# A change to a kernel

A Trainium2 kernel in raw Bass. Each change is traced through the code before it is run; then its result is given, and at the end why.

## The inputs

From the reference program:

~~~python
kernel_name = 'mk_adj_preln_d4_adj_r2_d4a346'
~~~

The reference program's inputs, by name, type and shape:

~~~text
x: float32 [4096, 128]
adj: float32 [4096, 4096]
L0_gnn_weight: float32 [128, 128]
L0_gnn_bias: float32 [128]
L1_gnn_weight: float32 [256, 128]
L2_gnn_W: float32 [128, 128]
L3_gnn_W1: float32 [128, 128]
L3_gnn_b1: float32 [128]
L3_gnn_W2: float32 [128, 128]
L3_gnn_b2: float32 [128]
~~~

## The kernel

This version passes the check below. Parts that the changes do not touch are left out, as marked.

~~~python
import numpy as np
import concourse.bass as bass
from concourse import mybir
from contextlib import ExitStack
F32, BF16, F8, I32, U32 = (mybir.dt.float32, mybir.dt.bfloat16, mybir.dt.float8e4, mybir.dt.int32,
                           mybir.dt.uint32)
F32R = mybir.dt.float32r
ALU = mybir.AluOpType
ACT = mybir.ActivationFunctionType
AX = mybir.AxisListType.X
ts, ds = bass.ts, bass.ds
P = 128
G = 4
# ... lines 14 to 19 left out
TOP = 4
LIST = 16
MAIN = 5
# ... lines 23 to 36 left out
def program(nc, x, adj, w0, b0, w1, w2, w31, b31, w32, b32, out):
    N, F = x.shape
    NT = N // P
    NG = NT // G
    FE = F + 1
# ... lines 42 to 44 left out
    with ctx:
        def sb(name, shape, dt):
            return ctx.enter_context(nc.sbuf_tensor(name, shape, dt))
        def sem(name):
            return ctx.enter_context(nc.semaphore(name))
# ... lines 50 to 56 stand in the diff
        ring3 = sb("adj_ring", [P, RING - 1, G, G * P], F32R)
        sb("ring_end", [P, (NT * FW * 2 - (RING - 1) * G * G * P * 4) // 4], F32)
        partsA = spare[:, :].rearrange("p (t w) -> p t w", t=NT)
        partsB = sb("partsB", [P, NT, FW], BF16)
        side = sb("side", [P, NT, F], F32)
        with ExitStack() as shared:
            rows = shared.enter_context(nc.sbuf_tensor("rows", [P, 2, N], F32))
        over_sel = rows[:, 0, 0:NT * P // 2].bitcast(BF16).rearrange("p (t s) -> p t s", t=NT)
        over_rows = rows[:, 1, :].rearrange("p (t f) -> p t f", t=NT)
        halves = sb("layer_halves", [P, NT, 2, F], F32R)
        rec = (side[:, :, :].rearrange("p t f -> p (t f)")[:, 0:NT * (OVER + 1)].bitcast(BF16)
               .rearrange("p (t k w) -> p t k w", t=NT, k=2))
        panel = sb("panel", [P, G, NT, P], F8)
        first = sb("first", [P, 2, NT, P], F8)
        wide = sb("wide", [P, NT, F], F32)
        zT = wide[:, :, :].rearrange("p t f -> p (t f)")
# ... lines 73 to 79 stand in the diff
                gath[:, 1, 2 * MAIN + FIRSTS + 1:3 * MAIN + FIRSTS + 1, :]]
        running = gath[:, 0, MAIN:MAIN + FIRSTS, :].rearrange("p (a q) f -> p a (q f)", a=2)
        firsts_all = gath[:, 1, MAIN:MAIN + G, :].rearrange("p q f -> p (q f)")
        ring1 = sb("adj_ring_last", [P, G, G * P], F32R)
        wideT = sb("product_turned", [P, 2, G * P], F32)
        sb("gath_end", [P, 2 * (LIST + 8) * F - (G + 2) * G * P], F32)
        gsc = sb("gsc", [P, G, FE], F32)
        rem = sb("rem", [P, G, FE], F32)
        agg = sb("agg", [P, G, FE], F32)
        xg = sb("xg", [P, G, F], F32)
        hn = sb("hn", [P, G, F], F32)
        hT = sb("hT", [P, G * P], F32)
# ... lines 92 to 96 left out
        W = {k: sb(k, [P, F], F32) for k in ("W0", "W1a", "W1b", "W2", "W31", "W32")}
# ... lines 98 to 112 left out
        rest = sb("rest", [P, NT * 7], F32)
        rest2 = sb("rest2", [P, NT * 7], F32)
# ... lines 115 to 117 left out
        IDX = sb("IDX", [P, NT, LIST], I32)
# ... lines 119 to 155 left out
        at = 4 * P + 4 * G * F
        TI, S = (spare[:, at + k * 2 * NT * TOP:at + (k + 1) * 2 * NT * TOP].bitcast(dt)
                     .rearrange("p (t k) -> p t k", k=TOP) for k, dt in ((0, I32), (1, F32)))
        at += 6 * NT * TOP
        top_v, top_i = (spare[:, at + k * 16 * G:at + (k + 1) * 16 * G].bitcast(dt)
                        .rearrange("p (q k) -> p q k", k=8) for k, dt in ((0, F32), (1, U32)))
        zs = spare[:, 0:4 * P].bitcast(F32).rearrange("p (r c) -> p r c", r=2)
        fin = spare[:, 4 * P:4 * P + 4 * G * F].bitcast(F32).rearrange("p (r q f) -> p r q f", r=2, q=G)
        D2INV = sb("D2INV", [P, NT], F32)
# ... lines 165 to 170 stand in the diff
        bank = [ctx.enter_context(nc.psum_tensor(f"bank{i}", [P, 512], F32)) for i in range(8)]
        psT, psW = bank[6], bank[7]
        pool_bank = [bank[0], bank[1], bank[4], bank[5]]
        psV = psT
        tri_bank = [bank[2], bank[3]]
# ... lines 176 to 178 left out
        sq_junk = bank[4][:, :].rearrange("p (q f) -> p q f", q=G)
# ... lines 180 to 187 left out
        s_x = sem("x_group_ready")
# ... lines 189 to 196 left out
        s_side = sem("side_ready")
        s_gsc = sem("operand_ready")
# ... lines 199 to 212 left out
        s_sum = sem("layer_product_taken")
# ... lines 214 to 228 left out
        s_gen_used = sem("general_chunk_used")
        s_gen = sem("general_chain")
        s_load = [sem(f"panel_loaded{i}") for i in range(G)]
        s_tri = sem("first_codes_in_psum")
        s_first = sem("first_chunk_ready")
        s_fp = sem("first_features_in_psum")
# ... lines 235 to 241 stand in the diff
        s_firsts_all = sem("firsts_of_group_ready")
        s_turned = sem("firsts_turned")
# ... lines 244 to 280 left out
        s_key = sem("keys_in_psum")
        s_keyrow = sem("key_chunk_ready")
        s_keyused = sem("key_row_used")
        s_top = sem("top_chain")
        s_topi = sem("top_lists_ready")
# ... lines 286 to 293 left out
        s_g2 = sem("last_features_stored")
        s_fin = sem("output_ready")
        s_out = [sem(f"output_stored{i}") for i in range(2)]
        s_last = sem("last_chain")
        waited = {k: sem(f"{k}_has_waited") for k in ("pe", "act", "dve", "pool")}
        block = ctx.enter_context(nc.Block())
        class Count:
            def __init__(self, base):
                self.base, self.k = base, 0
            def up(self):
                self.k += 1
                return self.base + self.k
# ... lines 306 to 337 left out
        def grp(t, g):
            return t[:, ds(g * G, G)]
        def turns(eng, body, first=0):
            body(first, True)
            with eng.Fori(first + 1, NG) as g:
                body(g, False)
        @block.sync
        def _(sp):
# ... lines 346 to 368 left out
            def turn(g, peeled):
                for q in range(G):
                    load_rows(g, q, peeled)
                    if not (peeled and q == 0):
                        if q:
                            store_panel(g, q - 1)
                        else:
                            store_panel(g - 1, G - 1)
# ... lines 377 to 394 left out
            with sp.If(short > 0):
                with sp.Fori(0, NT) as t:
                    with sp.Fori(0, N // 64) as c:
                        m = t * (N // 64) + c
                        sp.wait_ge(s_gen_used, m + 1)
                        sp.dma_start(general_mask[:, :], adj[ts(t, P), ts(c, 64)]).then_inc(s_gen_m, 16)
# ... lines 401 to 403 left out
            def load_overflow(g):
                sp.wait_ge(s_over_stored, 16 * (g + 1))
# ... lines 406 to 408 left out
            with sp.Fori(1, NG) as g:
                for c in range(NG):
                    sp.wait_ge(s_tri, NT * (g - 1) + BPB * (c + 1))
                    load_piece(g, c)
                load_overflow(g - 1)
            for ps in range(1, 4):
                if ps == 3:
                    for c in range(NG):
                        sp.wait_ge(s_lprod, (2 * NG - 1) * G + c // 2 + 1)
                        load_piece(0, c)
                    for g, c in FIRST_PAIR:
                        wait_widened(sp, g, c)
                        load_piece(g + 1, c) if g == 0 else load_piece(2, c)
                    with sp.Fori(3, NG) as g:
                        for c in range(NG):
                            wait_widened(sp, g - 1, c)
                            load_piece(g, c)
                def turn(g, peeled):
                    for q in range(G):
                        if peeled and ps == 1:
                            sp.wait_ge(s_tri, NT * (NG - 1) + 2 * BPB * (q + 1))
                        elif peeled and ps == 3:
                            wait_widened(sp, NG - 1, 2 * q)
                            wait_widened(sp, NG - 1, 2 * q + 1)
                        else:
                            sp.wait_ge(s_lprod, (g + (ps - 1) * NG) * G + q - G + 1)
# ... lines 435 to 441 stand in the diff
            pe.wait_ge(s_const, 8)
            pe.wait_ge(s_w0, 16)
            def aux_transposes(s, g, to=psT):
                pe.wait_ge(s_norm, g + s * NG + 1)
                if s:
                    pe.wait_ge(s_side, 1 + (g if s == 1 else NG if s == 2 else g + NG))
                for q in range(G):
                    i = pe.transpose(to[:, q * P:(q + 1) * P], hn[:, q, :], ident[:, :])
                i.then_inc(s_hTp, 1)
            def aux_products(s, g, to=(psW, psV)):
                pe.wait_ge(s_hT, g + s * NG + 1)
                pe.wait_ge(s_gsc, g + SPLIT_OF_PREP[s] * NG + 1)
# ... lines 454 to 475 left out
            def product_chunk(g, q, c, wait_parts):
                t = g * G + q
                if wait_parts:
                    pe.wait_ge(s_parts, c + 1)
                    if c == 3:
                        pe.wait_ge(s_gsc, NG + 1)
# ... lines 482 to 496 left out
            def turn(g, peeled):
                for q in range(1 if peeled else 0, G):
                    before = (g, q - 1) if q else (g - 1, G - 1)
                    for c in range(NT // BPB):
                        if c % 2 == 0:
                            transposes(g, q, c // 2)
                        product_chunk(*before, c, peeled and q == 1)
# ... lines 504 to 590 left out
            def product(u, g, q, ps, j0=0, j1=NT):
                if j0 == 0:
                    pe.wait_ge(s_load[q], 16 * (g + (ps - 1) * NG + 1))
                    pe.wait_ge(s_sum, (g + (ps - 1) * NG) * G + q + 1)
                    pe.sem_inc(waited["pe"], 1)
                i = blocks(u, q, j0, j1)
                if j1 == NT:
                    i.then_inc(s_lprod, 1)
# ... lines 599 to 686 left out
            pe.wait_ge(s_sum, 2 * NT + 4)
# ... lines 688 to 693 left out
            def keys(g, first_tile=False):
                for q in range(G):
                    t = g * G + q
                    pe.wait_ge(s_zs, t + 1)
                    for c in range(8):
# ... lines 699 to 706 left out
                        o = bank[c]
                        pe.matmul(o[:, :], zs[:, q % 2, :], zT[:, c * 512:(c + 1) * 512], start=True, stop=False)
                        pe.matmul(o[:, :], ones3[:, :], SQT[:, c * 512:(c + 1) * 512], start=False, stop=True
                                  ).then_inc(s_key, 1)
            keys(0, True)
            with pe.Fori(1, NG) as g:
# ... lines 713 to 721 stand in the diff
            for s, k in ((s_panel, 2), (s_first, 2), (s_side, 1), (s_keyrow, 8), (s_main_clear, G)):
                act.sem_inc(s, k)
            def std_of(s, g):
# ... lines 725 to 727 left out
            def hT_of(s, g, of=psT):
                act.wait_ge(s_hTp, g + s * NG + 1)
                act.activation(hT[:, :], of[:, :], ACT.Relu).then_inc(s_hT, 1)
            def side_of(s, g, of=psV):
                act.wait_ge(s_hw, g + s * NG + 1)
                act.copy(grp(side, g), of[:, :].rearrange("p (q f) -> p q f", q=G)).then_inc(s_side, 1)
            def part0(u, g):
                act.wait_ge(s_gsc, g + u * NG + 2)
                act.copy(part(u, g, 0), gsc[:, :, :]).then_inc(s_p0, 1)
# ... lines 737 to 739 left out
            def split(u, g):
                part0(u, g)
                part1(u, g)
# ... lines 743 to 748 left out
            def evac_chunk(t, q, c):
                act.wait_ge(s_tr, 4 * t + c + 1)
                act.sem_inc(waited["act"], 1)
# ... lines 752 to 778 left out
            def turn(g, peeled):
                for q in range(G):
                    if not (peeled and q == 0):
                        evac_panel(g, q, peeled)
                    if q == 1 and not peeled:
                        feat_store(g - 1)
                        part0(1, g - 1)
                    if q == 3 and not peeled:
                        part1(1, g - 1)
# ... lines 788 to 866 left out
            def turn(g, peeled):
                if not peeled:
                    after(3, 2, g - 1, ball_in)
                std_of(2, g)
# ... lines 871 to 888 left out
            def take_wide(g, r, first_pair=False):
                if not first_pair:
# ... lines 891 to 896 stand in the diff
            def turn(g, peeled):
                if not peeled:
# ... lines 899 to 904 stand in the diff
            with act.Fori(1, NG - 1) as g:
                turn(g, False)
            widen(0, 0, True)
            widen(0, 2, True)
            widen(0, 3, True)
# ... lines 910 to 915 stand in the diff
            ball_ln(NG - 1)
            widen(1, 2)
# ... lines 918 to 921 left out
            widen(1, 6)
            hT_of(3, NG - 1)
# ... lines 924 to 929 stand in the diff
            take_wide(1, 1, True)
            def z_out(g):
                act.wait_ge(s_zTp, g + 1)
                act.copy(zT[:, ds(g * G * P, G * P)], psT[:, :]).then_inc(s_zT, 1)
                act.wait_ge(s_sqTp, g + 1)
                act.copy(SQT[0:3, ds(g * G * P, G * P)], psW[0:3, :].bitcast(BF16)[:, 0:G * P]).then_inc(s_sqT, 1)
            def wide_turn(g, r, second=False, last=False):
# ... lines 937 to 953 left out
            wide_turn(NG - 1, 1, last=True)
# ... lines 955 to 959 left out
                act.activation(simil[:, :, :], dist[:, :, :], ACT.Exp, scale=-0.5).then_inc(s_exp, 1)
            def second_std(g):
# ... lines 962 to 970 stand in the diff
            def turn(g, peeled, second_group=False, last=False):
                for q in range(G):
                    t = g * G + q
                    if not (last and q == G - 1):
                        if not (peeled and q == 0):
                            act.wait_ge(s_key, 8 * t)
                        act.copy(zs[:, (q + 1) % 2, :], zT[:, ts(t + 1, P)]).then_inc(s_zs, 1)
                    act.wait_ge(s_keyused, t + 1)
                    for c in range(8):
                        if peeled and q == 0 and c == 6:
                            z_out(NG - 1)
                        act.wait_ge(s_key, 8 * t + c + 1)
                        act.copy(rows[:, q % 2, c * 512:(c + 1) * 512], bank[c][:, :]).then_inc(s_keyrow, 1)
                    if not peeled:
                        if q == 1:
                            similarities(g - 1)
                            if not second_group:
                                last_operand(g - 2)
                        if q == 2 and not second_group:
                            part1(5, g - 2)
                        if q == (2 if last else 3):
                            second_std(g - 1)
# ... lines 993 to 1003 left out
            act.wait_ge(s_g2, 16 * NG)
            with act.Fori(0, NG // 2) as h:
                for r in range(2):
                    g = h * 2 + r
                    act.wait_ge(s_fin, g + 1)
                    act.dma_start(out[ds(g * G * P, G * P), :].rearrange("(t p) f -> p t f", p=P),
                                 fin[:, r, :, :]).then_inc(s_out[r], 16)
            for r in range(2):
                act.wait_ge(s_out[r], 16 * (NG // 2))
        @block.gpsimd
        def _(pool):
            pool.iota(blank[:, :], pattern=[[0, LIST * P // BLANKS], [P, BLANKS // P]], base=0,
                      channel_multiplier=1, allow_small_or_imprecise_dtypes=True).then_inc(s_const, 1)
            pool.memset(ident[:, :], 0.0).then_inc(s_const, 1)
            pool.wait_ge(s_const, 2)
            pool.affine_select(out=ident[:, :], in_=ident[:, :], compare_op=ALU.not_equal, fill=1.0, base=0,
                               pattern=[[-1, P]], channel_multiplier=1).then_inc(s_const, 1)
            pool.iota(code_row[:, :], pattern=[[-1, P]], base=P, channel_multiplier=0,
                      allow_small_or_imprecise_dtypes=True)
            pool.iota(block_code[:, :, :], pattern=[[-P, NT], [0, 7]], base=N - P, channel_multiplier=0,
                      allow_small_or_imprecise_dtypes=True)
# ... lines 1025 to 1030 stand in the diff
            pool.memset(upto[:, :], 16.0).then_inc(s_upto, 1)
            pool.memset(eps_ln[:, :], LN_EPS)
            pool.memset(eps_dist[:, :], DISTANCE_EPS)
            pool.memset(ones_col[:, :], 1.0)
            pool.memset(ones3[:, :], 1.0)
            pool.memset(gsc[:, :, F:FE], 1.0).then_inc(s_const, 1)
# ... lines 1037 to 1039 left out
            pool.affine_select(out=tri[:, :], in_=ident[:, :], compare_op=ALU.is_ge, fill=-1.0, base=0,
                               pattern=[[-1, P]], channel_multiplier=1).then_inc(s_const, 1)
            pool.affine_select(out=ones3[:, :], in_=ones3[:, :], compare_op=ALU.is_ge, fill=0.0, base=2,
                               pattern=[[0, P]], channel_multiplier=-1).then_inc(s_const, 1)
            pool.sem_inc(s_rem, 1)
            pool.sem_inc(s_found1, 1)
            def remainder(u, g):
                pool.wait_ge(s_p0, g + u * NG + 1)
                pool.tensor_tensor(rem[:, :, :], gsc[:, :, :], part(u, g, 0), ALU.subtract).then_inc(s_rem, 1)
            def part2(u, g):
                m = g + THIRD[u] * NG
                pool.wait_ge(s_p1, m + 1)
                pool.tensor_tensor(part(u, g, 2), rem[:, :, :], part(u, g, 1), ALU.subtract).then_inc(s_parts, 1)
                pool.wait_ge(s_parts, m + 1)
            def split(u, g):
                remainder(u, g)
                part2(u, g)
            pool.wait_ge(s_upto, 1)
            pool.affine_select(out=upto[:, :], in_=upto[:, :], compare_op=ALU.is_ge, fill=0.0, base=0,
                               pattern=[[1, NG]], channel_multiplier=-1).then_inc(s_upto, 1)
# ... lines 1060 to 1129 left out
            def turn(g, peeled):
                if not peeled:
                    pool.wait_ge(s_counted, 3 * g)
                for q in range(G):
                    count_lists(g, q, peeled)
                    if q == 0 and not peeled:
                        own_rows(g - 1)
                        remainder(1, g - 1)
                    if q == 2 and not peeled:
                        part2(1, g - 1)
                pool.tensor_scalar(blank_now[:, :, :], listed[:, :, :], 0.0, None, ALU.is_equal
                                   ).then_inc(s_list_idx, 1)
                pool.wait_ge(s_list_idx, ISTEPS_OF_LIST * g + 1)
                pool.tensor_tensor(blank_now[:, :, :], blank_now[:, :, :],
                                   blank[:, :].unsqueeze(1).to_broadcast([P, G, LIST]), ALU.mult
                                   ).then_inc(s_list_idx, 1)
                pool.wait_ge(s_list_idx, ISTEPS_OF_LIST * g + 2)
                pool.tensor_tensor(blank_now[:, :, :], blank_now[:, :, :], listed[:, :, :], ALU.subtract
                                   ).then_inc(s_list_idx, 1)
                pool.wait_ge(s_list_idx, ISTEPS_OF_LIST * g + 3)
                pool.sem_inc(waited["pool"], 1)
                pool.tensor_scalar(list_idx[:, :, :], blank_now[:, :, :], 1.0, float(N), ALU.mult, ALU.add
                                   ).then_inc(s_list_idx, 1)
# ... lines 1153 to 1190 left out
            def store_overflow(g):
                pool.wait_ge(s_over_max, g + 1)
                pool.sem_inc(waited["pool"], 1)
                pool.indirect_dma_start(over_dram, bass.IndirectOffsetOnAxis(over_now[:, OVER:OVER + 1], axis=0),
                                        over_max, None).then_inc(s_over_stored, 16)
            def turn(g, peeled):
                for q in range(G):
                    gathers(g, q)
                    if q == 1:
                        rows_landed(g, q)
                        overflow_gathers(g)
                    if q == 3:
                        store_overflow(g)
# ... lines 1204 to 1208 left out
            def low(u, g):
                pool.wait_ge(s_p0, g + u * NG + 1)
                pool.tensor_tensor(halves[:, ds(g * G, G), 1, :], gsc[:, :, 0:F],
                                   halves[:, ds(g * G, G), 0, :].bitcast(F32), ALU.subtract).then_inc(s_rem, 1)
# ... lines 1213 to 1215 left out
            with pool.Fori(0, NG - 2) as g:
# ... lines 1217 to 1222 left out
            widen(0, 6)
            low(4, NG - 1)
            widen(1, 7)
# ... lines 1226 to 1272 stand in the diff
            def bias3(k):
                return B[k][:, :].unsqueeze(1).to_broadcast([P, G, F])
            def normalise(s, g):
                n = g + s * NG
                dve.wait_ge(s_x, n + 1)
                for q in range(G):
                    i = dve.bn_stats(st[:, q, :], xg[:, q, :])
                i.then_inc(s_stats, 1)
                dve.wait_ge(s_stats, n + 1)
                dve.sem_inc(waited["dve"], 1)
# ... lines 1283 to 1294 left out
            def operand(s, g, of=psW):
# ... lines 1296 to 1298 left out
                ps = of[:, :].rearrange("p (q f) -> p q f", q=G)
                if s == 3:
                    dve.tensor_tensor(gsc[:, :, 0:F], ps, per_row(grp(DINV, g)), ALU.mult).then_inc(s_gsc, 1)
                else:
                    dve.tensor_copy(gsc[:, :, 0:F], ps).then_inc(s_gsc, 1)
            def first_stats(g, r):
# ... lines 1305 to 1308 left out
                dve.sem_inc(waited["dve"], 1)
# ... lines 1310 to 1344 left out
            def take_product(u, T, q):
                dve.wait_ge(s_lprod, T + 1)
                w = WIDTH[u]
                dve.tensor_reduce(agg[:, q, 0:w], bank[q][:, 0:3 * w].rearrange("p (k f) -> p f k", k=3),
                                  axis=AX, op=ALU.add).then_inc(s_sum, 1)
# ... lines 1350 to 1380 left out
            def lists(g, q, peeled, second):
                t = g * G + q
                before = (g, q - 1) if q else (0 if second else g - 1, G - 1)
# ... lines 1384 to 1408 left out
                dve.tensor_reduce(agg[:, q, :], bank[q % 2][:, 0:FW].rearrange("p (k f) -> p f k", k=3),
                                  axis=AX, op=ALU.add).then_inc(s_agg, 1)
# ... lines 1411 to 1418 left out
            def turn(g, peeled, second=False):
                for q in range(G):
                    lists(g, q, peeled, second)
# ... lines 1422 to 1620 left out
            def remainder(g):
                dve.wait_ge(s_p0, g + 2 * NG + 1)
                dve.tensor_tensor(rem[:, :, :], gsc[:, :, :], part(2, g, 0), ALU.subtract).then_inc(s_rem, 1)
            def part2(g):
                dve.wait_ge(s_p1, g + 2 * NG + 1)
                dve.tensor_tensor(part(2, g, 2), rem[:, :, :], part(2, g, 1), ALU.subtract).then_inc(s_parts, 1)
            def turn(g, peeled, second=False, last=False):
                before = 0 if second else g - 1
# ... lines 1629 to 1741 left out
            def turn(g, peeled):
                for q in range(G):
                    take_product(2, g * G + q, q)
                if not peeled:
                    operand_ball(g - 1)
                c = Count(5 * NG + g * 2)
                dve.wait_ge(s_sum, (g + 1) * G + 4)
                dve.wait_ge(s_side, g + 2)
                dve.tensor_tensor(tmp[:, :, :], agg[:, :, 0:F], grp(side, g), ALU.add).then_inc(s_post, 1)
                dve.wait_ge(s_post, c.up())
                dve.tensor_tensor(xg[:, :, :], grp(X, g), tmp[:, :, :], ALU.add).then_inc(s_x, 1)
                dve.tensor_tensor(grp(X, g), grp(X, g), tmp[:, :, :], ALU.add).then_inc(s_post, 1)
                dve.wait_ge(s_post, c.up())
                normalise(2, g)
                dve.wait_ge(s_norm, g + 2 * NG + 1)
                half_square(g)
# ... lines 1758 to 1804 left out
            def turn(g, peeled):
                for q in range(G):
                    take_product(3, (g + NG) * G + q, q)
                if not peeled:
                    operand(3, g - 1)
                dve.wait_ge(s_sum, (g + NG + 1) * G + 4)
                ball_out(g)
                c = Count(7 * NG + g)
                dve.tensor_tensor(xg[:, :, :], grp(X, g), tmp[:, :, :], ALU.add).then_inc(s_x, 1)
                dve.tensor_tensor(grp(X, g), grp(X, g), tmp[:, :, :], ALU.add).then_inc(s_post, 1)
                dve.wait_ge(s_post, c.up())
                normalise(3, g)
            turns(dve, turn)
            operand(3, NG - 1)
            def turn(g, r, peeled=False):
# ... lines 1820 to 1824 left out
                dve.tensor_tensor(tmp[:, :, :], bank[2 + r][:, :].rearrange("p (q f) -> p q f", q=G),
                                  per_row(grp(DINV, g)), ALU.mult).then_inc(s_post, 1)
                dve.wait_ge(s_post, c.up())
                dve.sem_inc(s_back_used, 1)
                dve.tensor_tensor(tmp[:, :, :], tmp[:, :, :], bias3("b31"), ALU.add).then_inc(s_post, 1)
                dve.wait_ge(s_post, c.up())
                dve.scalar_tensor_tensor(xg[:, :, :], tmp[:, :, :], SLOPE, tmp[:, :, :], ALU.mult, ALU.max).then_inc(s_z, 1)
# ... lines 1832 to 1836 left out
                dve.tensor_copy(grp(SQ, g), sqg[:, :]).then_inc(s_post, 1)
# ... lines 1838 to 1842 left out
                dve.tensor_tensor(sqr[:, :], sqh[:, :], sqp[:, :, 0], ALU.subtract).then_inc(s_post, 1)
# ... lines 1844 to 1846 left out
                dve.tensor_tensor(sqp[:, :, 2], sqr[:, :], sqp[:, :, 1], ALU.subtract).then_inc(s_post, 1)
                dve.wait_ge(s_post, c.up())
                assert c.k == 12
                dve.sem_inc(s_sqp, 1)
            turn(0, 0, True)
            turn(1, 1)
# ... lines 1853 to 1861 stand in the diff
                dve.wait_ge(s_exp, g + 1)
                dve.tensor_copy(grp(S, g), simil[:, :, :]).then_inc(s_w, 1)
                dve.tensor_reduce(ssum[:, :], simil[:, :, :], axis=AX, op=ALU.add).then_inc(s_w, 1)
            def second_degree(g):
                dve.wait_ge(s_w, 2 * (g + 1))
                dve.tensor_tensor(sdeg[:, :], ssum[:, :], grp(DEG, g), ALU.add).then_inc(s_sdeg, 1)
# ... lines 1868 to 1879 stand in the diff
                for q in range(G):
                    t = g * G + q
                    dve.wait_ge(s_keyrow, 8 * (t + 1) + 8)
                    if q == 0 and not first_group:
                        dve.wait_ge(s_topi, 2 * before + 1)
                    dve.sem_inc(waited["dve"], 1)
                    dve.max(top_v[:, q, :], rows[:, q % 2, :]).then_inc(s_top, 1)
                    if not first_group:
                        if q == 0:
                            distances(before)
                        if q == 1:
                            take_similarities(before)
                        if q == 3:
                            second_inverse(before)
                    dve.wait_ge(s_top, t + 1)
# ... lines 1895 to 1907 stand in the diff
                turn(g, False)
            def top_values(q):
                t = NT - G + q
                dve.wait_ge(s_keyrow, 8 * (t + 1) + 8)
                dve.max(top_v[:, q, :], rows[:, q % 2, :]).then_inc(s_top, 1)
# ... lines 1913 to 1918 stand in the diff
            distances(NG - 2)
            top_indices(0)
# ... lines 1921 to 1926 left out
            scaled_rows(NG - 2)
            top_values(3)
            dve.wait_ge(s_top, NT)
            dve.scalar_tensor_tensor(d2[:, :, :], top_v[:, :, 0:TOP], -2.0, per_row(grp(SQ, NG - 1), TOP),
                                     ALU.mult, ALU.add).then_inc(s_topi, 1)
            dve.wait_ge(s_topi, 2 * NG - 1)
# ... lines 1933 to 1936 left out
            second_inverse(NG - 1)
            scaled_rows(NG - 1)
# ... lines 1939 to 1977 stand in the diff
    import concourse.bacc as bacc
    from concourse.bass_utils import run_bass_kernel_spmd as run
    nc = bacc.Bacc("TRN2", target_bir_lowering=False, num_devices=1)
    arrays, args = {}, []
    for name in _INS:
        a = np.ascontiguousarray(inputs[name])
        arrays[f"in_{name}"] = a
        args.append(nc.dram_tensor(f"in_{name}", a.shape, mybir.dt.from_np(a.dtype), kind="ExternalInput").ap())
    out = nc.dram_tensor("out_x", inputs['x'].shape, F32, kind="ExternalOutput").ap()
    program(nc, *args, out)
    return run(nc, [arrays], core_ids=[0]).results[0]["out_x"]
~~~

## The check

Each version is built for the chip and then run in the instruction-level simulator with its race detector on. The run must end, and the outputs must be finite and agree with the reference within bounds. A version can fail by a data race, a semaphore race, a deadlock, NaN or inf, wrong values, a read of memory that it has not written, or a refusal by the build. The simulator fills memory that was never written with NaN and refuses most reads of bytes that still belong to an earlier tile.

## Change 1, to the kernel above

~~~diff
--- before.py
+++ after.py
@@ -50,7 +50,8 @@
         adjT_dram = nc.dram_tensor("adjT_panels", (NT, P, NT * P // 2), BF16).ap()
         feat_dram = nc.dram_tensor("pool_features", (N + BLANKS, F), F32).ap()
         over_dram = nc.dram_tensor("overflow_maxima", (N + BLANKS, F), F32).ap()
-        g2_dram = nc.dram_tensor("last_features", (N, F), F32).ap()
+        side_dram = nc.dram_tensor("last_rows", (N, F), F32).ap()
+        column_dram = nc.dram_tensor("nearest_columns", (NG, P, G * TOP), BF16).ap()
         X = sb("X", [P, NT, F], F32)
         with ExitStack() as shared:
             spare = shared.enter_context(nc.sbuf_tensor("partsA", [P, NT * FW], BF16))
@@ -73,7 +74,14 @@
         with ExitStack() as shared:
             gath = shared.enter_context(nc.sbuf_tensor("gath", [P, 2, LIST + 8, F], F32))
         over_gath = gath[:, 0, MAIN + FIRSTS:MAIN + FIRSTS + OVER, :]
-        near = [gath[:, i // G, (i % G) * TOP:(i % G + 1) * TOP, :] for i in range(2 * G)]
+        near_a = halves[:, :, :, :].bitcast(F32).rearrange("p t k f -> p (t k) f")
+        near_b = gath[:, :, :, :].rearrange("p a s f -> p (a s) f")
+        near_c = spare[:, 4096:4096 + 2 * G * TOP * F].bitcast(F32).rearrange("p (s f) -> p s f", f=F)
+        NEAR_A = 2 * NT // TOP
+        NEAR_B = 2 * (LIST + 8) // TOP
+        near = ([near_a[:, i * TOP:(i + 1) * TOP, :] for i in range(NEAR_A)]
+                + [near_b[:, i * TOP:(i + 1) * TOP, :] for i in range(NEAR_B)]
+                + [near_c[:, i * TOP:(i + 1) * TOP, :] for i in range(NT - NEAR_A - NEAR_B)])
         over_max = gath[:, 1, MAIN + FIRSTS, :]
         main = [gath[:, 0, 0:MAIN, :], gath[:, 1, 0:MAIN, :],
                 gath[:, 1, MAIN + FIRSTS + 1:2 * MAIN + FIRSTS + 1, :],
@@ -165,6 +173,23 @@
         own_code = D2INV
         first_mv = [mv, d2[:, :, 0:nc.vector.BN_AGGR_DIM]]
         first_std = [std, v[0]]
+        at += 32 * G
+        top_now = spare[:, at - 16 * G:at].bitcast(I32).rearrange("p (q k) -> p q k", k=8)
+        NK = G * TOP
+        near_col = spare[:, at:at + 2 * NK].bitcast(F32)
+        near_and = spare[:, at + 2 * NK:at + 4 * NK].bitcast(I32).rearrange("p (q k) -> p q k", k=TOP)
+        near_lo = spare[:, at + 4 * NK:at + (4 + NG) * NK].rearrange("p (g c) -> p g c", g=NG)
+        lo_all = [rows[:, 0, r * NK * 64:(r + 1) * NK * 64].bitcast(BF16) for r in range(2)]
+        col_hot = [rows[:, 0, (r + 2) * NK * 64:(r + 3) * NK * 64].bitcast(BF16) for r in range(2)]
+        tile_ge = rows[:, 1, 0:NK * (NT + 1)].rearrange("p (c b) -> p c b", b=NT + 1)
+        tile_hot = [rows[:, 1, (r + 1) * 1024:(r + 1) * 1024 + NK * NT].rearrange("p (c b) -> p c b", b=NT)
+                    for r in range(2)]
+        looked = rows[:, 1, 3072:3072 + TOP * 3 * NT].rearrange("p (c k b) -> p c k b", c=TOP, k=3)
+        d2_rest = rest[:, 0:NT]
+        d2_parts = rest2[:, 0:3 * NT // 2].bitcast(BF16).rearrange("p (k b) -> p k b", k=3)
+        tile_start = sb("tile_start", [P, NT + 1], F32)
+        own_column = sb("own_column", [P, 1], F32)
+        d2_near = sb("d2_near", [P, G, TOP], F32)
         sg = sb("sg", [P, G, TOP], F32)
         ring = [ring3[:, k, :, :] for k in range(RING - 1)] + [ring1[:, :, :]]
         piece = panel[:, :, :, :].rearrange("p q b i -> p (q b i)").rearrange("p (c q n) -> p c q n", c=NG, q=G)
@@ -235,7 +260,16 @@
         s_fp_used = sem("first_features_taken")
         s_idx = sem("indices_staged")
         s_gath = [sem(f"rows_gathered{i}") for i in range(G)]
-        s_gath2 = [sem(f"nearest_gathered{i}") for i in range(2 * G)]
+        s_gath2 = [sem(f"nearest_gathered{i}") for i in range(G)]
+        s_and = sem("nearest_columns_split")
+        s_cols = sem("nearest_columns_ready")
+        s_cols_stored = sem("nearest_columns_stored")
+        s_lo = [sem(f"nearest_columns_loaded{r}") for r in range(2)]
+        s_hot = sem("column_one_hot_ready")
+        s_tile_hot = sem("tile_one_hot_chain")
+        s_d2p = sem("second_inverse_parts")
+        s_look = sem("second_inverse_in_psum")
+        s_look_used = sem("second_inverse_taken")
         s_gath_used = sem("gathered_used")
         s_tree = sem("pairwise_maxima")
         s_own = sem("own_rows_ready")
@@ -435,7 +469,30 @@
                         load_panel(g, q)
                     if peeled and ps == 1:
                         load_overflow(NG - 1)
-                turns(sp, turn)
+                if ps < 3:
+                    turns(sp, turn)
+                else:
+                    turn(0, True)
+            def store_columns(g):
+                sp.wait_ge(s_cols, g + 1)
+                sp.dma_start(column_dram[g, :, :], near_lo[:, g, :]).then_inc(s_cols_stored, 16)
+            def load_columns(g):
+                sp.wait_ge(s_cols_stored, 16 * (g + 1))
+                if g < 2:
+                    sp.wait_ge(s_keyused, NT - 1 + 2)
+                else:
+                    sp.wait_ge(s_hot, g - 1)
+                sp.dma_start(lo_all[g % 2], column_dram[g, :, :].rearrange("p c -> (p c)").partition_broadcast(P)
+                             ).then_inc(s_lo[g % 2], 16)
+            for g in range(NG - 1):
+                store_columns(g)
+            load_columns(0)
+            load_columns(1)
+            store_columns(NG - 1)
+            for g in range(1, NG):
+                turn(g, False)
+                if g + 1 < NG:
+                    load_columns(g + 1)
             sp.wait_ge(s_g2, 16 * NG)
         @block.tensor
         def _(pe):
@@ -713,9 +770,27 @@
                 keys(g)
             pe.wait_ge(s_keyrow, 8 * NT + 8)
             first_products(5, 3, None)
-            with pe.Fori(1, NG) as g:
-                for q in range(G):
+            def look_up(g, r):
+                pe.wait_ge(s_hot, g + 1)
+                pe.wait_ge(s_d2p, 4)
+                pe.wait_ge(s_look_used, g * G + 1)
+                pe.sem_inc(waited["pe"], 1)
+                for q in range(G):
+                    for k in range(TOP):
+                        i = pe.matmul(bank[4 + q][:, k * 3 * NT:(k + 1) * 3 * NT],
+                                      col_hot[r][:, (q * TOP + k) * P:(q * TOP + k + 1) * P],
+                                      d2_parts[:, :, :].rearrange("p k b -> p (k b)"), start=True, stop=True)
+                    i.then_inc(s_look, 1)
+            def last_products(g, r):
+                product(5, g, 0, 3)
+                look_up(g, r)
+                for q in range(1, G):
                     product(5, g, q, 3)
+            look_up(0, 0)
+            last_products(1, 1)
+            with pe.Fori(1, NG // 2) as h:
+                last_products(2 * h, 0)
+                last_products(2 * h + 1, 1)
         @block.scalar
         def _(act):
             act.wait_ge(s_const, 8)
@@ -891,6 +966,10 @@
                     act.wait_ge(s_back, g - 1)
                 act.wait_ge(s_slot, NG * (g + 1) if not first_pair else 2 * NG - 1 + g)
                 act.copy(wideT[:, r, :], bank[r][:, :]).then_inc(s_wideT, 1)
+            def store_rows(g):
+                act.wait_ge(s_side, NG + g + 2)
+                act.dma_start(side_dram[ds(g * G * P, G * P), :].rearrange("(t p) f -> p t f", p=P),
+                              grp(side, g)).then_inc(s_g2, 16)
             def high(u, g):
                 act.wait_ge(s_gsc, g + u * NG + 2)
                 act.copy(halves[:, ds(g * G, G), 0, :], gsc[:, :, 0:F]).then_inc(s_p0, 1)
@@ -899,6 +978,7 @@
                     hT_of(3, g - 1)
                     side_of(3, g - 1)
                     high(4, g - 1)
+                    store_rows(g - 1)
                 ball_out(g)
                 std_of(3, g)
             turn(0, True)
@@ -910,6 +990,7 @@
             hT_of(3, NG - 2)
             side_of(3, NG - 2)
             high(4, NG - 2)
+            store_rows(NG - 2)
             widen(0, 5)
             widen(1, 0)
             ball_norms(NG - 1)
@@ -924,6 +1005,7 @@
             widen(0, 7)
             side_of(3, NG - 1)
             high(4, NG - 1)
+            store_rows(NG - 1)
             widen(2, 0)
             take_wide(0, 0, True)
             widen(2, 2)
@@ -962,9 +1044,6 @@
                 act.wait_ge(s_sdeg, g + 1)
                 act.activation(sstd[:, :], sdeg[:, :], ACT.Sqrt).then_inc(s_sstd2, 1)
             def last_operand(g):
-                act.wait_ge(s_gsc, g + 5 * NG + 2)
-                act.dma_start(g2_dram[ds(g * G * P, G * P), :].rearrange("(t p) f -> p t f", p=P),
-                              gsc[:, :, 0:F]).then_inc(s_g2, 16)
                 part0(5, g)
             act.wait_ge(s_zT, NG - 1)
             act.copy(zs[:, 0, :], zT[:, 0:P]).then_inc(s_zs, 1)
@@ -1025,6 +1104,10 @@
             pool.iota(row_code[:, :], pattern=[[P, NT]], base=-N, channel_multiplier=1,
                       allow_small_or_imprecise_dtypes=True)
             pool.iota(own_code[:, :], pattern=[[-P, NT]], base=N, channel_multiplier=-1,
+                      allow_small_or_imprecise_dtypes=True)
+            pool.iota(tile_start[:, :], pattern=[[P, NT + 1]], base=0, channel_multiplier=0,
+                      allow_small_or_imprecise_dtypes=True)
+            pool.iota(own_column[:, :], pattern=[[0, 1]], base=0, channel_multiplier=1,
                       allow_small_or_imprecise_dtypes=True)
             pool.memset(ones_bf[:, :], 1.0)
             pool.memset(over_before[:, :], 0.0)
@@ -1226,47 +1309,62 @@
             with pool.Fori(2, NG) as g:
                 for c in ON_POOL:
                     widen(g, c)
-            with pool.Fori(0, NG) as g:
-                split(5, g)
             pool.wait_ge(s_g2, 16 * NG)
-            near_idx = [IDX[:, r, :] for r in range(2)]
-            def stage_near(g, r):
-                pool.tensor_copy(near_idx[r], TI[:, ds(g * G, G), :].rearrange("p q k -> p (q k)")).then_inc(s_idx, 1)
-            def last_gathers(g, r, q):
-                t = g * G + q
-                pool.wait_ge(s_sum, 2 * NT + t + 2)
-                if q == 0:
-                    pool.wait_ge(s_idx, NT + g + 1)
+            def nearest(g, q):
+                pool.wait_ge(s_keyused, g * G + q + 1 + 2)
                 pool.sem_inc(waited["pool"], 1)
                 for k in range(TOP):
-                    pool.indirect_dma_start(near[r * G + q][:, k, :], None, g2_dram,
-                                            bass.IndirectOffsetOnAxis(near_idx[r][:, q * TOP + k:q * TOP + k + 1], axis=0)
-                                            ).then_inc(s_gath2[r * G + q], 16)
-            def last_group(g, r, first_pair=False, last=False):
-                for q in range(G):
-                    if q == 2 and not last:
-                        if not (first_pair and r == 0):
-                            pool.wait_ge(s_gath_used, NT + g * G + 4)
-                        stage_near(g + 1, 1 - r)
-                    if not first_pair:
-                        pool.wait_ge(s_gath_used, NT + (g - 2) * G + q + 1 + 4)
-                    last_gathers(g, r, q)
-            stage_near(0, 0)
-            last_group(0, 0, True)
-            last_group(1, 1, True)
-            with pool.Fori(1, NG // 2 - 1) as h:
-                last_group(2 * h, 0)
-                last_group(2 * h + 1, 1)
-            pool.wait_ge(s_topi, 2 * NG)
-            last_group(NG - 2, 0)
-            last_group(NG - 1, 1, last=True)
+                    pool.indirect_dma_start(near[g * G + q][:, k, :], None, side_dram,
+                                            bass.IndirectOffsetOnAxis(top_now[:, q, k:k + 1], axis=0)
+                                            ).then_inc(s_gath2[q], 16)
+            def columns_of(g):
+                return grp(TI, g).rearrange("p q k -> p (q k)")
+            def near_columns(g):
+                pool.wait_ge(s_and, g + 1)
+                pool.tensor_copy(near_lo[:, g, :], near_and.rearrange("p q k -> p (q k)")).then_inc(s_cols, 1)
+            for g in range(NG):
+                for q in range(G):
+                    if g == NG - 1 and q == G - 1:
+                        split(5, NG - 2)
+                        split(5, NG - 1)
+                    nearest(g, q)
+                    if q == 0 and g > 0:
+                        near_columns(g - 1)
+                    if q == 1 and g > 1:
+                        remainder(5, g - 2)
+                    if q == 2 and g > 1:
+                        part2(5, g - 2)
+            near_columns(NG - 1)
+            def one_hots(g, r):
+                pool.wait_ge(s_lo[r], 16 * (g // 2 + 1))
+                if g > 1:
+                    pool.wait_ge(s_look, G * (g - 1))
+                pool.tensor_scalar(col_hot[r].rearrange("p (c i) -> p c i", c=NK),
+                                   lo_all[r].rearrange("p (i c) -> p c i", c=NK),
+                                   own_column[:, 0:1], None, ALU.is_equal).then_inc(s_hot, 1)
+                pool.wait_ge(s_topi, 2 * (g + 1))
+                pool.tensor_copy(near_col, columns_of(g)).then_inc(s_tile_hot, 1)
+                pool.wait_ge(s_tile_hot, 4 * g + 1)
+                pool.tensor_tensor(tile_ge, near_col.unsqueeze(2).to_broadcast([P, NK, NT + 1]),
+                                   tile_start[:, :].unsqueeze(1).to_broadcast([P, NK, NT + 1]), ALU.subtract
+                                   ).then_inc(s_tile_hot, 1)
+                pool.wait_ge(s_tile_hot, 4 * g + 2)
+                pool.tensor_scalar(tile_ge, tile_ge, 0.0, None, ALU.is_ge).then_inc(s_tile_hot, 1)
+                pool.wait_ge(s_tile_hot, 4 * g + 3)
+                if g > 1:
+                    pool.wait_ge(s_look_used, G * (g - 1) + 1)
+                pool.tensor_tensor(tile_hot[r], tile_ge[:, :, 0:NT], tile_ge[:, :, 1:NT + 1], ALU.subtract
+                                   ).then_inc(s_tile_hot, 1)
+                pool.wait_ge(s_tile_hot, 4 * g + 4)
+            for g in range(NG):
+                one_hots(g, g % 2)
         @block.vector
         def _(dve):
             V = [t[:, :] for t in v]
             dve.wait_ge(s_const, 8)
             dve.wait_ge(s_first_rows, 16)
             for s, k in ((s_gsc, 1), (s_agg, 2), (s_sum, 4), (s_code_used, 4), (s_fp_used, 4), (s_gath_used, 4), (s_over_clear, 1),
-                         (s_keyused, 2), (s_gen_used, 1), (s_x, NG)):
+                         (s_keyused, 2), (s_gen_used, 1), (s_x, NG), (s_look_used, 1)):
                 dve.sem_inc(s, k)
             def per_row(t2, width=F):
                 return t2.unsqueeze(2).to_broadcast([P, G, width])
@@ -1853,9 +1951,14 @@
             with dve.Fori(1, NG // 2) as h:
                 turn(2 * h, 0)
                 turn(2 * h + 1, 1)
+            def columns_in_tile(g):
+                if not isinstance(g, int) or g > 0:
+                    dve.wait_ge(s_cols, g)
+                dve.tensor_scalar(near_and, top_now[:, :, 0:TOP], P - 1, None, ALU.bitwise_and).then_inc(s_and, 1)
             def distances(g):
                 dve.wait_ge(s_keyused, (g + 1) * G + 2)
                 dve.tensor_copy(grp(TI, g), top_i[:, :, 0:TOP]).then_inc(s_topi, 1)
+                columns_in_tile(g)
                 dve.wait_ge(s_topi, 2 * (g + 1))
                 dve.tensor_scalar(d2c[:, :, :], d2[:, :, :], 0.0, None, ALU.max).then_inc(s_d2, 1)
             def take_similarities(g):
@@ -1868,12 +1971,10 @@
             def second_inverse(g):
                 dve.wait_ge(s_sstd2, g + 1)
                 dve.reciprocal(sinv[:, :], sstd[:, :]).then_inc(s_sinv, 1)
-            def scaled_rows(g, first_group=False):
+            def scaled_rows(g):
                 dve.wait_ge(s_sinv, 2 * g + 1)
                 dve.tensor_copy(grp(D2INV, g), sinv[:, :]).then_inc(s_sinv, 1)
                 gsc_free(5, g)
-                if not first_group:
-                    dve.wait_ge(s_g2, 16 * g)
                 dve.tensor_tensor(gsc[:, :, 0:F], grp(side, g), per_row(sinv[:, :]), ALU.mult).then_inc(s_gsc, 1)
             def turn(g, first_group, second_group=False):
                 before = 0 if second_group else g - 1
@@ -1895,13 +1996,15 @@
                     if q == 3:
                         dve.scalar_tensor_tensor(d2[:, :, :], top_v[:, :, 0:TOP], -2.0, per_row(grp(SQ, g), TOP),
                                                  ALU.mult, ALU.add).then_inc(s_topi, 1)
+                    if not first_group:
+                        dve.wait_ge(s_gath2[q], 16 * TOP * g)
                     dve.sem_inc(waited["dve"], 1)
                     dve.max_index(top_i[:, q, :], top_v[:, q, :], rows[:, q % 2, :]).then_inc(s_keyused, 1)
                     if not first_group:
                         if q == 1:
                             second_degree(before)
                         if q == 3:
-                            scaled_rows(before, second_group)
+                            scaled_rows(before)
             turn(0, True)
             turn(1, False, True)
             with dve.Fori(2, NG - 1) as g:
@@ -1913,6 +2016,8 @@
             def top_indices(q):
                 t = NT - G + q
                 dve.wait_ge(s_top, t + 1)
+                dve.wait_ge(s_gath2[q], 16 * TOP * (NG - 1))
+                dve.sem_inc(waited["dve"], 1)
                 dve.max_index(top_i[:, q, :], top_v[:, q, :], rows[:, q % 2, :]).then_inc(s_keyused, 1)
             dve.wait_ge(s_topi, 2 * (NG - 2) + 1)
             top_values(0)
@@ -1939,39 +2044,51 @@
             top_indices(3)
             dve.wait_ge(s_keyused, NT + 2)
             dve.tensor_copy(grp(TI, NG - 1), top_i[:, :, 0:TOP]).then_inc(s_topi, 1)
+            columns_in_tile(NG - 1)
             dve.wait_ge(s_sinv, 2 * NG)
-            def last(h, r, peeled):
-                g = 2 * h + r
-                c = Count(g * 16)
-                dve.tensor_copy(sg[:, :, :], grp(S, g)).then_inc(s_last, 1)
-                dve.wait_ge(s_last, c.up())
+            dve.tensor_copy(d2_parts[:, 0, :], D2INV[:, :]).then_inc(s_d2p, 1)
+            dve.wait_ge(s_d2p, 1)
+            dve.tensor_tensor(d2_rest, D2INV[:, :], d2_parts[:, 0, :], ALU.subtract).then_inc(s_d2p, 1)
+            dve.wait_ge(s_d2p, 2)
+            dve.tensor_copy(d2_parts[:, 1, :], d2_rest).then_inc(s_d2p, 1)
+            dve.wait_ge(s_d2p, 3)
+            dve.tensor_tensor(d2_parts[:, 2, :], d2_rest, d2_parts[:, 1, :], ALU.subtract).then_inc(s_d2p, 1)
+            LAST_STEPS = G * 6 + 3
+            def last(g):
+                r = g % 2
+                c = Count(g * LAST_STEPS)
                 for q in range(G):
                     t = g * G + q
-                    take_product(5, (g + 2 * NG) * G + q, q)
-                    dve.wait_ge(s_sum, (g + 2 * NG) * G + q + 5)
-                    dve.wait_ge(s_gath2[r * G + q], 16 * TOP * (h + 1))
-                    for k in range(TOP - 1):
-                        dve.scalar_tensor_tensor(agg[:, q, 0:F], near[r * G + q][:, k, :], sg[:, q, k:k + 1],
+                    take_product(5, 2 * NT + t, q)
+                    dve.wait_ge(s_look, t + 1)
+                    dve.wait_ge(s_tile_hot, 4 * (g + 1))
+                    dve.tensor_tensor(looked, bank[4 + q][:, 0:TOP * 3 * NT].rearrange("p (c k b) -> p c k b", c=TOP, k=3),
+                                      tile_hot[r][:, q * TOP:(q + 1) * TOP, :].unsqueeze(2).to_broadcast([P, TOP, 3, NT]),
+                                      ALU.mult).then_inc(s_look_used, 1)
+                    dve.wait_ge(s_look_used, t + 2)
+                    dve.tensor_reduce(d2_near[:, q, :], looked.rearrange("p c k b -> p c (k b)"), axis=AX, op=ALU.add
+                                      ).then_inc(s_last, 1)
+                    dve.wait_ge(s_last, c.up())
+                    dve.tensor_tensor(sg[:, q, :], S[:, t, :], d2_near[:, q, :], ALU.mult).then_inc(s_last, 1)
+                    dve.wait_ge(s_last, c.up())
+                    dve.wait_ge(s_sum, 2 * NT + t + 5)
+                    dve.wait_ge(s_gath2[q], 16 * TOP * (g + 1))
+                    for k in range(TOP):
+                        dve.scalar_tensor_tensor(agg[:, q, 0:F], near[t][:, k, :], sg[:, q, k:k + 1],
                                                  agg[:, q, 0:F], ALU.mult, ALU.add).then_inc(s_last, 1)
                         dve.wait_ge(s_last, c.up())
-                    dve.scalar_tensor_tensor(agg[:, q, 0:F], near[r * G + q][:, TOP - 1, :], sg[:, q, TOP - 1:TOP],
-                                             agg[:, q, 0:F], ALU.mult, ALU.add).then_inc(s_gath_used, 1)
-                dve.wait_ge(s_gath_used, NT + (g + 1) * G + 4)
                 dve.tensor_tensor(tmp[:, :, :], agg[:, :, 0:F], per_row(grp(D2INV, g)), ALU.mult).then_inc(s_last, 1)
                 dve.wait_ge(s_last, c.up())
                 dve.tensor_tensor(tmp[:, :, :], tmp[:, :, :], bias3("b32"), ALU.add).then_inc(s_last, 1)
                 dve.wait_ge(s_last, c.up())
-                if not peeled:
-                    dve.wait_ge(s_out[r], 8 * (g - r))
+                if g > 1:
+                    dve.wait_ge(s_out[r], 16 * (g // 2))
                 dve.tensor_tensor(fin[:, r, :, :], grp(X, g), tmp[:, :, :], ALU.add).then_inc(s_last, 1)
                 dve.wait_ge(s_last, c.up())
-                assert c.k == 16, c.k
+                assert c.k == LAST_STEPS, c.k
                 dve.sem_inc(s_fin, 1)
-            last(0, 0, True)
-            last(0, 1, True)
-            with dve.Fori(1, NG // 2) as h:
-                last(h, 0, False)
-                last(h, 1, False)
+            for g in range(NG):
+                last(g)
 _INS = ['x', 'adj', 'L0_gnn_weight', 'L0_gnn_bias', 'L1_gnn_weight', 'L2_gnn_W', 'L3_gnn_W1', 'L3_gnn_b1',
         'L3_gnn_W2', 'L3_gnn_b2']
 def kernel(**inputs):
~~~

### Trace

1. The diff in order:
   - `g2_dram` becomes `side_dram` and `column_dram`.
   - `near` becomes 32 tile slots over `halves`, `gath` and `spare`.
   - New views are laid over `spare`, `rows`, `rest`, `rest2`, plus three small SBUF tensors.
   - `s_gath2` shrinks to G; nine new semaphore names appear, among them `s_cols_stored` (one) and `s_lo` (two).
   - SP stores and reloads column lists between panel turns.
   - PE gains `look_up` in banks 4 to 7.
   - ACT stores `side` early, and `last_operand` loses its DMA.
   - Pool gathers during the key stage, then builds one-hots.
   - DVE gains `columns_in_tile`, gather waits, `d2_parts` and a new unrolled `last`.

2. Sizes. Eight key chunks of 512 give N=4096, NT=32, NG=8. A bank of 512 split as `(q f)` gives F=128. In `spare`, `at` is 2560, then 3328 after `6 * NT * TOP`, then 3456 after `32 * G`. `top_now` is 3392 to 3456, which is exactly `top_i`. `near_col` is 3456 to 3488, `near_and` 3488 to 3520, `near_lo` 3520 to 3648, `near_c` 4096 to 8192. NEAR_A=16, NEAR_B=12, remainder 4, and `near_c` holds 16 rows of F, so 4 slots. No overlaps arise among these.

3. `rows`: `lo_all` takes 0 to 2048 of row 0 and `col_hot` 2048 to 4096. In row 1, `tile_ge` ends at 528, `tile_hot` sits at 1024 and 2048, and `looked` ends at 3456. All fit.

4. Could these overwrite key rows still being read? `load_columns(0)` waits `s_keyused` at 33. The base is 2, so tiles 0 to 30 are finished, and tile 30 is the last user of row 0. `one_hots(0)` writes row 1, and its `s_topi` wait of 2 is met early. However, Pool has already passed `nearest(7,3)`, which waits `s_keyused` at 34, so tile 31 is finished. This closes.

5. Could gathers hit `halves` or `gath` while layer 4 uses them? A gather waits for `max_index` of its tile, whose keys need every z chunk, and those follow the layer-4 products and `wideT` transposes. Ordered. `part(5, ...)` must avoid `spare`, since the passing code keeps `zs` and `TI` there at the same time.

6. `store_rows(g)` waits `s_side` at NG+g+2. The base is 1, NG increments come from layer 1, and `side_of(3,g)` brings it to NG+g+2. Loop trips store 0 to 5, then 6 and 7 follow, giving 128. Remaining waits on `s_g2` are all for `16 * NG`, the full total, so shared in-flight increments do no harm there.

7. `top_i` reuse: `max_index` of group g waits `s_gath2[q]` at 64*g. For g=1 that is the four gathers of group 0; for g=7 it is 448. Only one set of four per q is in flight, and every wait names a set boundary. This closes. `distances` reads `top_i` ahead of `max_index` in the same turn.

8. Could Pool and DVE deadlock? `columns_in_tile(g)` waits `s_cols` at g, which is `near_columns(g-1)`, run after `nearest(g,0)`; that needs only `max_index(g,0)`, already issued. At (g,1) `remainder(5,g-2)` needs `part0`, issued by ACT at q=1 after `scaled_rows(g-2)` of the previous DVE turn. ACT's `part1` at q=2 then needs that remainder, whose Pool predecessor needs `max_index(g,1)`; DVE gets `s_exp` from ACT at q=1. At the end both `split` calls precede `nearest(7,3)`, and `scaled_rows(NG-1)` precedes `top_indices(3)`. No cycle shows in the printed lines.

9. Lookup arithmetic. `col_hot[k, c, i]` is 1 where item (i,c) has local column k. The matmul gives `d2_parts[lo, 3, 32]`, four blocks of 96 columns, 384 in one bank. `tile_hot` is ge[b] minus ge[b+1], one at tile b. Summing three bf16 parts restores D2INV. Raw `side` rows times S times that value equal the old S times scaled rows. The mask 127 is exact in bf16 after the split.

10. PE and DVE in the tail: `look_up(0)` waits `s_look_used` 1, the base. `last_products(1,1)` runs one product, then waits 5, four reads of group 0, whose other products were already made. DVE at g=1 needs `s_look` 5, and that follows. `one_hots(2)` waits `s_look` 4, and `tile_hot` waits `s_look_used` 5. `load_columns(2)` waits `s_hot` 1. `LAST_STEPS` is 4*(1+1+4)+3=27, as `G * 6 + 3`. Banks differ between PE's products (0 to 3) and its lookup (4 to 7).

11. Now the column stores. `sp.dma_start(column_dram[g, :, :], near_lo[:, g, :]).then_inc(s_cols_stored, 16)` runs in `for g in range(NG - 1): store_columns(g)`. Each store waits only `s_cols` at g+1, a Pool count. Nothing waits for an earlier store's completion. Seven stores, worth 112, can be outstanding on one semaphore when `load_columns(0)` reaches `sp.wait_ge(s_cols_stored, 16 * (g + 1))`, that is 16.

12. Can the value 16 be reached without store 0 being complete? The Trainium skill's DMA page says completion is not FIFO per issuing engine, and that two in-flight DMAs sharing a semaphore can pass an intermediate wait through each other's increments; it asks for one semaphore per in-flight slot. So increments of stores 1 to 6 can meet the wait of 16, and `load_columns(1)` at 32 has the same exposure.

13. Does another line order store 0 before load 0? The added wait on `s_keyused` counts DVE work and carries no completion of a column store. `s_cols` and `s_and` count Pool and DVE instructions that do not wait for the store. SP issue order alone gives no completion order. After `store_columns(NG - 1)`, `load_columns(2)` waits 48 with 128 possible, so the pattern repeats; only a wait of 128 names all stores. The suspicion stands. By contrast, `s_lo` is split by parity, and each reload follows `s_hot`, which follows the previous wait.

14. Weighing: layout, arithmetic and the other handshakes close. The printed fault is the intermediate wait on `s_cols_stored` that increments from different unordered stores can meet. In timing the stores lie a key group apart, so values would likely be right; the detector is what would object. The same gap is also an unordered DRAM read after write, but the semaphore wait is its first form. The forecast is a semaphore race, with some doubt in case same-queue stores are treated as ordered.

Verdict before the run: it fails with a semaphore race (chance of passing: 40 in 100).

### Result

The version failed with a data race.

~~~text
RaceCondition: Single-core race (core 0)
WRITE(layer_halves) without proper synchronization with prior op WRITE(rows) which is Activation instruction #755, but this WRITE is only synchronized with Activation instructions through #744. The current op is SDMA packets on SWDGE queue 0 (qPoolDynamic) engines 0,1,2,3,4,5,6,7,8,9,10,11,12,13,14,15 (#223 on engine 0).
Prior Instruction I-6776 : ACT TensorCopy wait:S[keys_in_psum]>=17 out=[dt.float32@rows_set:[[8192, 128], [1, 512]]] in=[dt.float32@bank0_set:[[512, 128], [1, 512]]]  update:S[key_chunk_ready]++1
Current Instruction I-8099 :  PL DMACopy out=[dt.float32@layer_halves_set:[[8192, 128], [1, 128]]] in=[dt.float32@last_rows_set:[[128, 4096], [1, 128]], dt.int32@partsA_set+1696:[[6192, 128], [1, 1]], R[Pool_last_index_8097]] queue=qPoolDynamic mode=Copy oob_is_err=True cce_op=AluOpType.bypass single_packet=False ant_dge_precooked=False  update:S[nearest_gathered0]+=16
~~~

## Trying a fix

The message sets the gather that fills `layer_halves` for tile 0 (`nearest_gathered0`) against ACT #755, the key copy into `rows` at `keys_in_psum` 17, tile 2's first chunk. The gather is ordered only through ACT #744. `rows` leaves its `ExitStack` before `halves` is allocated, and both hold 8192 words: one memory. `near_a = halves[...]` therefore lays 16 gather slots over live key rows, and later over `lo_all`, `col_hot` and `tile_hot`. Sixteen slots elsewhere are needed. `gath` and `spare` hold 16 during the keys; `wide` (zT) and `side` hold 8 each once the keys and `scaled_rows` end. With groups 4 to 7 in `wide` and `side`, they are therefore gathered afterwards, from `TI`, with no `max_index` wait on them. Step 12's intermediate waits on `s_cols_stored` also need ordered stores.

~~~diff
--- before.py
+++ after.py
@@ -75,12 +75,13 @@
             gath = shared.enter_context(nc.sbuf_tensor("gath", [P, 2, LIST + 8, F], F32))
         over_gath = gath[:, 0, MAIN + FIRSTS:MAIN + FIRSTS + OVER, :]
-        near_a = halves[:, :, :, :].bitcast(F32).rearrange("p t k f -> p (t k) f")
         near_b = gath[:, :, :, :].rearrange("p a s f -> p (a s) f")
         near_c = spare[:, 4096:4096 + 2 * G * TOP * F].bitcast(F32).rearrange("p (s f) -> p s f", f=F)
-        NEAR_A = 2 * NT // TOP
         NEAR_B = 2 * (LIST + 8) // TOP
-        near = ([near_a[:, i * TOP:(i + 1) * TOP, :] for i in range(NEAR_A)]
-                + [near_b[:, i * TOP:(i + 1) * TOP, :] for i in range(NEAR_B)]
-                + [near_c[:, i * TOP:(i + 1) * TOP, :] for i in range(NT - NEAR_A - NEAR_B)])
+        EARLY = (NEAR_B + G) // G
+        near = ([near_b[:, i * TOP:(i + 1) * TOP, :] for i in range(NEAR_B)]
+                + [near_c[:, i * TOP:(i + 1) * TOP, :] for i in range(G)]
+                + [wide[:, i * TOP:(i + 1) * TOP, :] for i in range(NT // TOP)]
+                + [side[:, i * TOP:(i + 1) * TOP, :] for i in range(NT // TOP)])
+        assert len(near) == NT
         over_max = gath[:, 1, MAIN + FIRSTS, :]
         main = [gath[:, 0, 0:MAIN, :], gath[:, 1, 0:MAIN, :],
@@ -476,4 +477,6 @@
             def store_columns(g):
                 sp.wait_ge(s_cols, g + 1)
+                if g > 0:
+                    sp.wait_ge(s_cols_stored, 16 * g)
                 sp.dma_start(column_dram[g, :, :], near_lo[:, g, :]).then_inc(s_cols_stored, 16)
             def load_columns(g):
@@ -1328,5 +1331,6 @@
                         split(5, NG - 2)
                         split(5, NG - 1)
-                    nearest(g, q)
+                    if g < EARLY:
+                        nearest(g, q)
                     if q == 0 and g > 0:
                         near_columns(g - 1)
@@ -1336,4 +1340,13 @@
                         part2(5, g - 2)
             near_columns(NG - 1)
+            pool.wait_ge(s_topi, 2 * NG)
+            def late_nearest(g):
+                for q in range(G):
+                    pool.wait_ge(s_gath2[q], 16 * TOP * g)
+                    pool.sem_inc(waited["pool"], 1)
+                    for k in range(TOP):
+                        pool.indirect_dma_start(near[g * G + q][:, k, :], None, side_dram,
+                                                bass.IndirectOffsetOnAxis(TI[:, g * G + q, k:k + 1], axis=0)
+                                                ).then_inc(s_gath2[q], 16)
             def one_hots(g, r):
                 pool.wait_ge(s_lo[r], 16 * (g // 2 + 1))
@@ -1359,4 +1372,6 @@
             for g in range(NG):
                 one_hots(g, g % 2)
+                if g + EARLY < NG:
+                    late_nearest(g + EARLY)
         @block.vector
         def _(dve):
@@ -1977,5 +1992,5 @@
                 gsc_free(5, g)
                 dve.tensor_tensor(gsc[:, :, 0:F], grp(side, g), per_row(sinv[:, :]), ALU.mult).then_inc(s_gsc, 1)
-            def turn(g, first_group, second_group=False):
+            def turn(g, first_group, second_group=False, gathered=True):
                 before = 0 if second_group else g - 1
                 for q in range(G):
@@ -1997,5 +2012,5 @@
                         dve.scalar_tensor_tensor(d2[:, :, :], top_v[:, :, 0:TOP], -2.0, per_row(grp(SQ, g), TOP),
                                                  ALU.mult, ALU.add).then_inc(s_topi, 1)
-                    if not first_group:
+                    if gathered and not first_group:
                         dve.wait_ge(s_gath2[q], 16 * TOP * g)
                     dve.sem_inc(waited["dve"], 1)
@@ -2008,6 +2023,8 @@
             turn(0, True)
             turn(1, False, True)
-            with dve.Fori(2, NG - 1) as g:
+            with dve.Fori(2, EARLY + 1) as g:
                 turn(g, False)
+            with dve.Fori(EARLY + 1, NG - 1) as g:
+                turn(g, False, gathered=False)
             def top_values(q):
                 t = NT - G + q
@@ -2017,6 +2034,4 @@
                 t = NT - G + q
                 dve.wait_ge(s_top, t + 1)
-                dve.wait_ge(s_gath2[q], 16 * TOP * (NG - 1))
-                dve.sem_inc(waited["dve"], 1)
                 dve.max_index(top_i[:, q, :], top_v[:, q, :], rows[:, q % 2, :]).then_inc(s_keyused, 1)
             dve.wait_ge(s_topi, 2 * (NG - 2) + 1)
~~~

No slot lies over `rows` now. The wait on `s_topi` for 16 follows every key, the last `side` read and the `TI` copies, so `wide` and `side` are free by then. A late set on `s_gath2[q]` is issued only after the 64 * g before it has landed, so every wait names whole sets and no semaphore is added. Column stores follow each other likewise. Left-out views of `rest`, `rest2`, `spare` or `gath` remain the chief risk, which keeps the odds near even. Chance of passing: 57 in 100.

The patched version failed with a data race.

~~~text
RaceCondition: Single-core race (core 0)
WRITE(partsA) without proper synchronization with prior op READ(partsA) which is DVE instruction #3010, but this WRITE is only synchronized with DVE instructions through #3009.
Prior Instruction I-11913 : DVE TensorScalarPtr out=[dt.int32@partsA_set+1744:[[6192, 128], [1, 16]]] in=[dt.int32@partsA_set+1696:[[6192, 128], [8, 4], [1, 4]], 127] op0=AluOpType.bitwise_and reverse0=False op1=AluOpType.bypass reverse1=False apply_transpose=False is_tensor_scalar_addr=False is_scalar_tensor_tensor=False is_tensor_tensor_scan=False negate_second_output=False  update:S[nearest_columns_split]++1
Current Instruction I-11919 : DVE MaxIndex out=[dt.uint32@partsA_set+1696:[[6192, 128], [1, 8]]] in=[dt.float32@partsA_set+1664:[[6192, 128], [1, 8]], dt.float32@rows_set:[[8192, 128], [1, 4096]]]  update:S[key_row_used]++1
~~~

### A second try, on top of the first

The overlap of gathers and key rows no longer shows; a second fault now does, also made by change 1. I-11913 is the `bitwise_and` of `columns_in_tile`, DVE #3010, which reads `top_now` at `partsA_set+1696`. I-11919 is the `max_index` that rewrites the same `top_i` words for q = 0, and it is ordered only through #3009. In between, DVE waits on `s_topi`, the count of the copy ahead of the mask, on `s_top`, and in some groups on the gathers. None of these counts the mask. Its own increment goes to `s_and`, which only Pool awaits. A DVE wait for `s_and` at g + 1 is needed before the next `max_index`. Inside `columns_in_tile` it serves every turn and the tail. The other printed rewrites in `last` and `one_hots` follow a wait on their reader.

~~~diff
--- before.py
+++ after.py
@@ -1971,4 +1971,5 @@
                     dve.wait_ge(s_cols, g)
                 dve.tensor_scalar(near_and, top_now[:, :, 0:TOP], P - 1, None, ALU.bitwise_and).then_inc(s_and, 1)
+                dve.wait_ge(s_and, g + 1)
             def distances(g):
                 dve.wait_ge(s_keyused, (g + 1) * G + 2)
~~~

The mask is the only instruction that raises `s_and`, once per group, so g + 1 means that this group's read of `top_now` is over before any later `max_index`. DVE waits for its own issued instruction, so no cycle can arise. What remains is whatever the first two races hid: left-out views of `rest`, `rest2`, `wide` or `side`, the late gathers, and the lookup's values in the tail, none of which has certainly been reached yet. Chance of passing: 62 in 100.

The patched version passed the check.

The pass confirms the relocation of the slots and the wait for the mask together, in the simulator; nothing ran on a chip. The relocation removes the shared bytes, and the wait supplies the order that the second message found missing. No run shows that a chip would spoil `top_i` without that wait: the mask and `max_index` share VectorE's strict FIFO queue, so the wait is shown only to satisfy the checker. The patch gives up gathering groups 4 to 7 during the keys: they follow `pool.wait_ge(s_topi, 2 * NG)`. The serialised column stores were not tested alone, and the second message does not name the group whose `max_index` raced.

## Why change 1 failed

`rows` is released at the end of its `with ExitStack() as shared:` block, so the next allocation of equal size, `halves`, takes its bytes. The gather for tile 0 and the key copies of tile 2 follow the same `s_keyused` count and nothing orders them with each other. Before the change `near` lay in `gath` and was filled after the keys. A chip would be harmed, by the code: the two writes share bytes in either order, so keys or gathered rows are spoiled. Ordering alone would not help, because `lo_all` and `col_hot` later overwrite row 0 too.

The second fault has its own rule: the checker does not take program order on DVE as proof that the mask's read is over before `max_index` writes. Before the change the last reader of `top_i` was the `TI` copy, and `dve.wait_ge(s_topi, 2 * (g + 1))` counted it. The mask was added as a later reader without such a wait.

The trace in hindsight. Step 5 went wrong. It asked "Could gathers hit `halves` or `gath` while layer 4 uses them?" and closed with "Ordered". That covers only earlier users of the name `halves`, and assumes that the buffer shares its bytes with nothing live in the key stage. Step 4 likewise looked for overwrites of key rows only by `load_columns` and `one_hots`, and step 14's "layout" closes falsely. Its "values would likely be right" is false as well: key copies for later tiles overwrite the gathered rows in `halves` before `last` reads them. The forecast named a semaphore race, where the run reported a data race.

The same idiom surrounds `partsA` and `gath`, whose fillers `ring_end` and `gath_end` pad the successors to size, so the printed code showed the overlay.

Step 7 checked the gathers' reads of `top_i` and noted that `distances` reads it ahead of `max_index`, but looked for no count of the mask's read. The second run reported that one, so step 7's "This closes" and step 14's statement that the other handshakes close are false as well.

The early wait on `s_cols_stored` in steps 12 and 13 is supported by the Trainium skill's DMA page, but no run reported it. The patched version does not have it: `store_columns` waits for `16 * g` before each store after the first.

To carry over. When a change gives a buffer a new use in a later stage, list every tensor that shares its bytes, here through an ExitStack closed before the next allocation, and check which of them is live in that stage. When it adds a reader, check that a wait counts that reader, or something ordered after it, before the next write.
